# A change to a kernel

A Trainium2 kernel in Tile for eight cores. Each change is traced through the code before it is run; then its result is given, and at the end why.

## The inputs

From the reference program:

~~~python
kernel_name = 'mk_seq_postln_d1_jaxref_r4_20a0b9'
_drawn_inputs = setup_float32
def setup_float32(seed: int=0):
    np.random.seed(seed)
    _w = jnp.asarray
    def _L0_attn_setup():
        import jax, jax.numpy as jnp
        import numpy as np
        HIDDEN = 512
        KEY = 512
        EPS = 1e-05
        key = jax.random.key(0)
        k1, k2, k3 = jax.random.split(key, 3)
        B, S = (4, 512)
        x = jax.random.normal(k1, (B, S, HIDDEN), dtype=jnp.float32)
        bq = 1.0 / np.sqrt(HIDDEN)
        qkv = jax.random.uniform(k2, (HIDDEN, KEY * 3), minval=-bq, maxval=bq, dtype=jnp.float32)
        bo = 1.0 / np.sqrt(KEY)
        o_proj = jax.random.uniform(k3, (KEY, HIDDEN), minval=-bo, maxval=bo, dtype=jnp.float32)
        gamma = jnp.ones((HIDDEN,), dtype=jnp.float32)
        beta = jnp.zeros((HIDDEN,), dtype=jnp.float32)
        return {'x': x, 'qkv': qkv, 'o_proj': o_proj, 'gamma': gamma, 'beta': beta}
    _L0_attn_in = _L0_attn_setup()
    def _L0_ffn_setup():
        import jax, jax.numpy as jnp
        import numpy as np
        TOP_K = 2
        key = jax.random.key(0)
        ks = jax.random.split(key, 5)
        B, S, D, INTER, E = (4, 512, 512, 512, 8)
        x = jax.random.normal(ks[0], (B, S, D), dtype=jnp.float32)
        w1 = jax.random.normal(ks[1], (INTER, D), dtype=jnp.float32) * (1.0 / np.sqrt(D))
        w3 = jax.random.normal(ks[2], (INTER, INTER), dtype=jnp.float32) * (1.0 / np.sqrt(INTER))
        w2 = jax.random.normal(ks[3], (D, INTER), dtype=jnp.float32) * (1.0 / np.sqrt(INTER))
        wr = jax.random.normal(ks[4], (E, D), dtype=jnp.float32) * (1.0 / np.sqrt(D))
        return {'x': x, 'w1': w1, 'w3': w3, 'w2': w2, 'wr': wr}
    _L0_ffn_in = _L0_ffn_setup()
    _d = {'L0_attn_x': _L0_attn_in['x'], 'L0_attn_qkv': _L0_attn_in['qkv'], 'L0_attn_o_proj': _L0_attn_in['o_proj'], 'L0_attn_gamma': _L0_attn_in['gamma'], 'L0_attn_beta': _L0_attn_in['beta'], 'L0_ffn_w1': _L0_ffn_in['w1'], 'L0_ffn_w3': _L0_ffn_in['w3'], 'L0_ffn_w2': _L0_ffn_in['w2'], 'L0_ffn_wr': _L0_ffn_in['wr']}
    _x0 = _d['L0_attn_x']
    _d['L0_attn_x'] = jax.random.normal(jax.random.fold_in(jax.random.key(0), 1), (4, 2048, 512), dtype=_x0.dtype)
    del _x0
    return _d
def setup_float32(seed=0):
    import zlib
    import numpy as np
    out = dict(_drawn_inputs(seed))
    spreads = {'L0_attn_gamma': (1.0, 0.6), 'L0_attn_beta': (0.0, 0.504)}
    factors = {'L0_attn_qkv': 3.067, 'L0_attn_o_proj': 2.912, 'L0_ffn_w1': 8.0, 'L0_ffn_wr': 8.0}
    for name, (base, spread) in spreads.items():
        noise = np.random.default_rng([zlib.crc32(name.encode()), seed]).standard_normal(out[name].shape)
        drawn = base * np.exp(spread * noise) if base else spread * noise
        out[name] = jnp.asarray(drawn.astype(out[name].dtype))
    for name, factor in factors.items():
        out[name] = (out[name] * factor).astype(out[name].dtype)
    return out
def setup_inputs():
    return {k: jnp.asarray(v).astype(jnp.bfloat16) for k, v in setup_float32(0).items()}
~~~

## The kernel

This version passes the check below.

~~~python
import math
from contextlib import ExitStack
import numpy as np
import concourse.bass as bass
from concourse import masks, mybir
from concourse.libnrt import get_dma_mask_from_physical, logical_to_physical_core_id
F32 = mybir.dt.float32
BF16 = mybir.dt.bfloat16
ACT = mybir.ActivationFunctionType
ALU = mybir.AluOpType
AX = mybir.AxisListType
ENG = mybir.EngineType
P = 128
NS = 8
EPS = 1e-5
NEG = -1e30
CHIP = [list(range(8))]
def input_shard_spec():
    blk = ("hbm", ("core_a", "core_b"))
    return {
        "L0_attn_x": (("core_a", "core_b"), None, None),
        "L0_attn_o_proj": (None, "hbm"),
        "L0_ffn_w1": blk,
        "L0_ffn_w3": blk,
        "L0_ffn_w2": blk,
    }
def _mask_table():
    t = np.zeros((2, P, 2 * P), np.float32)
    s = np.arange(P)
    t[:, :, :P] = np.where(s[None, :] <= s[:, None], 0.0, NEG)
    t[0, :, P:] = NEG
    return t
def kernel(tc, ins, outs):
    nc = tc.nc
    out = outs[0]
    x = ins["L0_attn_x"]
    qkv, wo = ins["L0_attn_qkv"], ins["L0_attn_o_proj"]
    gam, bet = ins["L0_attn_gamma"], ins["L0_attn_beta"]
    w1, w3, w2, wr = (ins["L0_ffn_" + n] for n in ("w1", "w3", "w2", "wr"))
    isq = 1.0 / math.sqrt(512.0)
    table = nc.inline_tensor(_mask_table(), name="mask_table")
    with ExitStack() as st:
        const = st.enter_context(tc.sbuf_pool(name="const", bufs=1))
        wk = st.enter_context(tc.sbuf_pool(name="wk", bufs=2))
        sm = st.enter_context(tc.sbuf_pool(name="sm", bufs=8))
        wo_ = st.enter_context(tc.sbuf_pool(name="wo_", bufs=4))
        dr = st.enter_context(tc.tile_pool(name="dr", bufs=1, space=bass.MemoryType.DRAM))
        ps_s = st.enter_context(tc.psum_pool(name="ps_s", bufs=4))
        ps_t = st.enter_context(tc.psum_pool(name="ps_t", bufs=2))
        ps_m = st.enter_context(tc.psum_pool(name="ps_m", bufs=2))
        ident = const.tile([P, P], BF16, name="ident")
        masks.make_identity(nc, ident[:])
        g4 = const.tile([P, 4], BF16, name="g4")
        b4 = const.tile([P, 4], BF16, name="b4")
        par_sp = nc.sync.partition_id() % 2
        pid_pool = nc.gpsimd.partition_id()
        nhalf = const.tile([P, 4], F32, name="nhalf")
        nc.gpsimd.memset(nhalf[:], -0.5)
        wqk = const.tile([P, 4, 1024], BF16, name="wqk")
        qv = qkv.rearrange("(b p) n -> p b n", p=P)
        xs = const.tile([P, 16, 512], BF16, name="xs")
        xr = x[0].rearrange("(j two q) f -> two q j f", two=2, q=P)
        xd = xs[:].rearrange("p (j two) f -> p two j f", two=2)
        def xload(w, j0, n):
            sel = par_sp if w == 0 else 1 - par_sp
            nc.sync.dma_start(xd[:, w, j0:j0 + n, :],
                              xr[bass.ds(sel, 1), :, j0:j0 + n, :].rearrange("o q j f -> q (o j) f"))
        for c in range(0, 1024, 256):
            nc.scalar.dma_start(wqk[:, :, c:c + 256], qv[:, :, c:c + 256])
        xload(0, 0, 1)
        xload(1, 0, 1)
        nc.sync.dma_start(g4[:], gam.rearrange("(b p) -> p b", p=P))
        xload(0, 1, 1)
        xload(1, 1, 1)
        nc.sync.dma_start(b4[:], bet.rearrange("(b p) -> p b", p=P))
        xload(0, 2, 2)
        xload(1, 2, 2)
        wvn = const.tile([P, 512], BF16, name="wvn")
        nc.gpsimd.dma_start(wvn[:], qkv.rearrange("(b p) n -> b p n", p=P)[bass.ds(pid_pool // 2, 1), :, 1024:1536]
                            .rearrange("o p n -> p (o n)"))
        mask = const.tile([P, 2 * P], BF16, name="mask")
        nc.gpsimd.dma_start(mask[:], table[bass.ds(pid_pool % 2, 1)].rearrange("o p f -> p (o f)"))
        won = const.tile([P, 4, 256], BF16, name="won")
        nc.sync.dma_start(won[:], wo.rearrange("(b p) n -> p b n", p=P))
        wn = const.tile([P, 3, 2, P], BF16, name="wn")
        for k, w in enumerate((w1, w3, w2)):
            nc.sync.dma_start(wn[:, k], w.rearrange("(b p) n -> p b n", p=P))
        xload(0, 4, 2)
        xload(1, 4, 2)
        xload(0, 6, 2)
        xload(1, 6, 2)
        wrs = const.tile([8, 512], BF16, name="wrs")
        nc.sync.dma_start(wrs[:], wr[:, :])
        iota8 = const.tile([P, 8], F32, name="iota8")
        nc.gpsimd.iota(iota8[:], [[1, 8]], base=0, channel_multiplier=0,
                       allow_small_or_imprecise_dtypes=True)
        frecv = const.tile([P, 8, 32], F32, name="frecv")
        nc.gpsimd.memset(frecv[:], 0.0)
        gf = const.tile([P, 4], F32, name="gf")
        gs = const.tile([P, 4], F32, name="gs")
        wqT = const.tile([P, 4, 512], BF16, name="wqT")
        wkT = const.tile([P, 4, 512], BF16, name="wkT")
        mm = const.tile([P, 4, 512], BF16, name="mm")
        dsb = const.tile([P, 4], BF16, name="dsb")
        csb = const.tile([P, 4], F32, name="csb")
        zs = const.tile([P, 16, 512], BF16, name="zs")
        zT = const.tile([P, 4, 2048], BF16, name="zT")
        yT = const.tile([P, 4, 1024], BF16, name="yT")
        wsh = const.tile([P, 4, 256], BF16, name="wsh")
        wall = const.tile([P, 8, 4, 256], BF16, name="wall")
        wvT = const.tile([P, 4, P], BF16, name="wvT")
        bbc = const.tile([P, 4, P], BF16, name="bbc")
        bo = const.tile([P, 512], F32, name="bo")
        xb = const.tile([P, NS, 512], F32, name="xb")
        x1 = const.tile([P, NS, 512], BF16, name="x1")
        x1T = const.tile([P, 4, NS * P], BF16, name="x1T")
        ot = const.tile([P, NS, 512], BF16, name="ot")
        wrT = const.tile([P, 4, 8], BF16, name="wrT")
        gate = const.tile([P, NS, 8], BF16, name="gate")
        lgs = const.tile([P, NS, 8], F32, name="lgs")
        h1 = const.tile([P, 4, NS * P], BF16, name="h1")
        fs = const.tile([P, 32], F32, name="fs")
        recv = dr.tile([NS, 7, P, 512], BF16, name="recv")
        def wfull(k, b):
            return wall[:, 2 * b:2 * b + 2, k, :]
        def wcols(k, b, c):
            return wall[:, 2 * b + c // 2, k, (c % 2) * P:(c % 2 + 1) * P]
        def transpose512(dst, src):
            for c2 in range(2):
                pt = ps_t.tile([P, 2, 4, P], BF16, name="pt")
                for ci in range(2):
                    for b in range(4):
                        c = 2 * c2 + ci
                        nc.tensor.transpose(pt[:, ci, b, :], src[:, b, c * P:(c + 1) * P], ident[:])
                view = pt[:].rearrange("p a b q -> p a (b q)")
                if c2 == 0:
                    nc.scalar.copy(dst[:, 0:2, :], view)
                else:
                    nc.vector.tensor_copy(dst[:, 2:4, :], view)
        def fold_qk():
            for i in range(4):
                pm = ps_m.tile([P, 512], F32, name="pm")
                for k in range(4):
                    nc.tensor.matmul(pm[:], lhsT=wqT[:, k, i * P:(i + 1) * P], rhs=wkT[:, k, :],
                                     start=k == 0, stop=k == 3)
                nc.scalar.activation(mm[:, i, :], pm[:], ACT.Identity, scale=gs[:, i:i + 1])
        def fold_d():
            pd = ps_s.tile([P, 4], F32, name="s")
            for k in range(4):
                for i in range(4):
                    nc.tensor.matmul(pd[:, k:k + 1], lhsT=wqk[:, i, k * P:(k + 1) * P], rhs=b4[:, i:i + 1],
                                     start=i == 0, stop=i == 3)
            nc.vector.tensor_scalar(dsb[:], pd[:], isq, None, ALU.mult)
        def fold_c():
            pc = ps_s.tile([P, 4], F32, name="s")
            for j in range(4):
                for k in range(4):
                    nc.tensor.matmul(pc[:, j:j + 1], lhsT=wkT[:, k, j * P:(j + 1) * P], rhs=dsb[:, k:k + 1],
                                     start=k == 0, stop=k == 3)
            nc.vector.tensor_tensor(csb[:], pc[:], gf[:], ALU.mult)
        def prep_blocks():
            pt = ps_t.tile([P, 4, P], BF16, name="pt")
            for v in range(4):
                nc.tensor.transpose(pt[:, v, :], wvn[:, v * P:(v + 1) * P], ident[:])
            nc.scalar.copy(wvT[:], pt[:])
            pt = ps_t.tile([P, 3, 2, P], BF16, name="pt")
            for k in range(3):
                for b in range(2):
                    nc.tensor.transpose(pt[:, k, b, :], wn[:, k, b, :], ident[:])
            nc.scalar.copy(wsh[:, 1:4, :], pt[:].rearrange("p k b q -> p k (b q)"))
        def prep_wvo():
            pw = ps_m.tile([P, 256], F32, name="pm")
            for v in range(4):
                nc.tensor.matmul(pw[:], lhsT=wvT[:, v, :], rhs=won[:, v, :], start=v == 0, stop=v == 3)
            nc.vector.tensor_copy(wsh[:, 0, :], pw[:])
        mvs = {}
        def ln_stats(g):
            mv = sm.tile([P, 2, 2], F32, name="mv")
            rs = sm.tile([P, 2], F32, name="rs")
            for t in range(2):
                stt = sm.tile([P, 6], F32, name="stt")
                nc.vector.bn_stats(stt[:], xs[:, 2 * g + t, :])
                nc.vector.bn_aggr(mv[:, t, :], stt[:])
            nc.gpsimd.tensor_scalar(rs[:], mv[:, :, 1], EPS, None, ALU.add)
            nc.gpsimd.tensor_tensor(rs[:], rs[:], nhalf[:, 0:2], ALU.pow)
            mvs[g] = (mv, rs)
        def ln_z(g):
            mv, rs = mvs[g]
            for t in range(2):
                nc.vector.tensor_scalar(zs[:, 2 * g + t, :], xs[:, 2 * g + t, :], mv[:, t, 0:1], rs[:, t:t + 1],
                                        ALU.subtract, ALU.mult)
        def residual(j):
            nc.vector.scalar_tensor_tensor(xb[:, j, :], xs[:, 2 * j, :], 2.0, bo[:], ALU.mult, ALU.add)
        def z_transpose(j):
            pt = ps_t.tile([P, 4, 2, P], BF16, name="pt")
            for t in range(2):
                for b in range(4):
                    nc.tensor.transpose(pt[:, b, t, :], zs[:, 2 * j + t, b * P:(b + 1) * P], ident[:])
            nc.scalar.copy(zT[:, :, j * 256:(j + 1) * 256], pt[:].rearrange("p b t q -> p b (t q)"))
        def yproj(j0, n):
            for jb in range(4):
                py = ps_m.tile([P, n * P], F32, name="pm")
                for i in range(4):
                    rhs = zT[:, i, j0 * 256:(j0 + n) * 256].rearrange("p (j w q) -> p j w q", w=2, q=P)[:, :, 0, :]
                    nc.tensor.matmul(py[:], lhsT=mm[:, i, jb * P:(jb + 1) * P], rhs=rhs, start=i == 0, stop=i == 3)
                nc.scalar.activation(yT[:, jb, j0 * P:(j0 + n) * P], py[:], ACT.Identity,
                                     scale=gf[:, jb:jb + 1], bias=csb[:, jb:jb + 1])
        S = {}
        def scores(j, then=lambda: None):
            nk = (2 * j + 2) * P
            nch = (nk + 511) // 512
            mx = sm.tile([P, 4], F32, name="mx")
            ss = []
            for c in range(nch):
                lo, hi = c * 512, min(nk, c * 512 + 512)
                s = ps_s.tile([P, 512], F32, name="s")
                last = c == nch - 1
                for b in range(4):
                    nc.tensor.matmul(s[:, 0:hi - lo], lhsT=yT[:, b, j * P:(j + 1) * P], rhs=zT[:, b, lo:hi],
                                     start=b == 0, stop=b == 3 and not last)
                if last:
                    nc.tensor.matmul(s[:, hi - lo - 256:hi - lo], lhsT=ident[:], rhs=mask[:],
                                     start=False, stop=True)
                nc.vector.reduce_max(mx[:, c:c + 1], s[:, 0:hi - lo], axis=AX.X)
                ss.append((s, lo, hi))
                if c == 0:
                    then()
            S[j] = dict(ss=ss, mx=mx, nch=nch)
        def expo(j):
            d = S[j]
            nch = d["nch"]
            nm = sm.tile([P, 1], F32, name="nm")
            nc.vector.tensor_reduce(nm[:], d["mx"][:, 0:nch], axis=AX.X, op=ALU.max, negate=True)
            pr = wk.tile([P, 2048], BF16, name="pr")
            l4 = sm.tile([P, 4], F32, name="l4")
            for c, (s, lo, hi) in enumerate(d["ss"]):
                nc.scalar.activation(pr[:, lo:hi], s[:, 0:hi - lo], ACT.Exp, bias=nm[:], scale=1.0,
                                     accum_out=l4[:, c:c + 1])
            d.update(pr=pr, l4=l4)
        def ptrans(j):
            d = S[j]
            prT = wk.tile([P, 16, P], BF16, name="prT")
            nt = 2 * j + 2
            for t0 in range(0, nt, 8):
                n = min(8, nt - t0)
                pt = ps_t.tile([P, 8, P], BF16, name="pt")
                for t in range(n):
                    nc.tensor.transpose(pt[:, t, :], d["pr"][:, (t0 + t) * P:(t0 + t + 1) * P], ident[:])
                if t0 == 0:
                    nc.vector.tensor_copy(prT[:, t0:t0 + n, :], pt[:, 0:n, :])
                else:
                    nc.scalar.copy(prT[:, t0:t0 + n, :], pt[:, 0:n, :])
            d["prT"] = prT
        def av(j):
            d = S[j]
            nt = 2 * j + 2
            po = ps_m.tile([P, 4, P], F32, name="pm")
            for b in range(4):
                for t in range(nt):
                    nc.tensor.matmul(po[:, b, :], lhsT=zs[:, t, b * P:(b + 1) * P], rhs=d["prT"][:, t, :],
                                     start=t == 0, stop=t == nt - 1)
            ls = sm.tile([P, 1], F32, name="ls")
            nc.vector.reduce_sum(ls[:], d["l4"][:, 0:d["nch"]], axis=AX.X)
            ri = sm.tile([P, 1], F32, name="ri")
            nc.vector.reciprocal(ri[:], ls[:])
            oT = wo_.tile([P, 4, P], BF16, name="oT")
            nc.vector.tensor_tensor(oT[:], po[:], gf[:].unsqueeze(2).to_broadcast([P, 4, P]), ALU.mult)
            d.update(oT=oT, ri=ri)
        def wvo(j):
            d = S[j]
            pu = ps_m.tile([P, 512], F32, name="pm")
            for b in range(4):
                nc.tensor.matmul(pu[:], lhsT=d["oT"][:, b, :], rhs=wfull(0, b), start=b == 0, stop=b == 3)
            u = wo_.tile([P, 512], F32, name="u")
            nc.vector.scalar_tensor_tensor(u[:], pu[:], d["ri"][:], xb[:, j, :], ALU.mult, ALU.add)
            stt = sm.tile([P, 6], F32, name="stt")
            mv = sm.tile([P, 2], F32, name="mv2")
            nc.vector.bn_stats(stt[:], u[:])
            nc.vector.bn_aggr(mv[:], stt[:])
            rr = sm.tile([P, 2], F32, name="rr")
            nc.gpsimd.tensor_scalar(rr[:, 0:1], mv[:, 1:2], EPS, None, ALU.add)
            nc.gpsimd.tensor_scalar(rr[:, 1:2], mv[:, 1:2], 1.0 + EPS, EPS * EPS, ALU.mult, ALU.add)
            nc.gpsimd.tensor_tensor(rr[:], rr[:], nhalf[:, 0:2], ALU.pow)
            d.update(u=u, mv=mv, rr=rr)
        def norm_x(j):
            d = S[j]
            mv, rr, u = d["mv"], d["rr"], d["u"]
            nc.vector.tensor_scalar(x1[:, j, :], u[:], mv[:, 0:1], rr[:, 0:1], ALU.subtract, ALU.mult)
            nb = sm.tile([P, 1], F32, name="nb")
            nc.vector.tensor_scalar(nb[:], mv[:, 0:1], rr[:, 1:2], -1.0, ALU.mult, ALU.mult)
            d["nb"] = nb
        def norm_o(j):
            d = S[j]
            nc.scalar.activation(ot[:, j, :], d["u"][:], ACT.Identity, scale=d["rr"][:, 1:2], bias=d["nb"][:])
        def x1_transpose(j):
            pt = ps_t.tile([P, 4, P], BF16, name="pt")
            for b in range(4):
                nc.tensor.transpose(pt[:, b, :], x1[:, j, b * P:(b + 1) * P], ident[:])
            nc.vector.tensor_copy(x1T[:, :, j * P:(j + 1) * P], pt[:])
        def logits(g):
            pl = ps_m.tile([P, 4, 8], F32, name="pm")
            for t in range(4):
                j = 4 * g + t
                for b in range(4):
                    nc.tensor.matmul(pl[:, t, :], lhsT=x1T[:, b, j * P:(j + 1) * P], rhs=wrT[:, b, :],
                                     start=b == 0, stop=b == 3)
            nc.vector.tensor_copy(lgs[:, 4 * g:4 * g + 4, :], pl[:])
        def gates(g):
            js = slice(4 * g, 4 * g + 4)
            m8 = sm.tile([P, 4, 8], F32, name="m8")
            i8 = sm.tile([P, 4, 8], mybir.dt.uint32, name="i8")
            for t in range(4):
                nc.vector.max(m8[:, t, :], lgs[:, 4 * g + t, :])
                nc.vector.max_index(i8[:, t, :], m8[:, t, :], lgs[:, 4 * g + t, :])
            idf = sm.tile([P, 4, 2], F32, name="idf")
            nc.vector.tensor_copy(idf[:], i8[:, :, 0:2])
            df = sm.tile([P, 4], F32, name="df")
            nc.vector.tensor_tensor(df[:], m8[:, :, 0], m8[:, :, 1], ALU.subtract)
            th = sm.tile([P, 4], F32, name="th")
            nc.scalar.activation(th[:], df[:], ACT.Tanh, scale=0.5)
            gg = sm.tile([P, 4, 2], F32, name="gg")
            nc.vector.tensor_scalar(gg[:, :, 0], th[:], 0.5, 0.5, ALU.mult, ALU.add)
            nc.vector.tensor_scalar(gg[:, :, 1], th[:], -0.5, 0.5, ALU.mult, ALU.add)
            oh = sm.tile([P, 2, 4, 8], F32, name="oh")
            for k in range(2):
                nc.vector.tensor_tensor(oh[:, k], iota8[:].unsqueeze(1).to_broadcast([P, 4, 8]),
                                        idf[:, :, k:k + 1].to_broadcast([P, 4, 8]), ALU.is_equal)
                nc.vector.tensor_tensor(oh[:, k], oh[:, k], gg[:, :, k:k + 1].to_broadcast([P, 4, 8]), ALU.mult)
            nc.vector.tensor_tensor(gate[:, js, :], oh[:, 0], oh[:, 1], ALU.add)
        def ffn1(j0, n, ibs=range(4)):
            w = slice(j0 * P, (j0 + n) * P)
            for ib in ibs:
                ph = ps_s.tile([P, n * P], F32, name="s")
                for b in range(4):
                    nc.tensor.matmul(ph[:], lhsT=wcols(1, b, ib), rhs=x1T[:, b, w], start=b == 0, stop=b == 3)
                nc.scalar.activation(h1[:, ib, w], ph[:], ACT.Silu)
        def ffn2(j):
            ph = ps_s.tile([P, 512], F32, name="s")
            for b in range(4):
                nc.tensor.matmul(ph[:], lhsT=h1[:, b, j * P:(j + 1) * P], rhs=wfull(2, b),
                                 start=b == 0, stop=b == 3)
            h2 = wk.tile([P, 512], BF16, name="h2")
            nc.scalar.activation(h2[:], ph[:], ACT.Silu)
            S[j]["h2"] = h2
        facc = []
        def facc_add(j):
            if not facc:
                facc.append(ps_m.tile([P, 4, 8], F32, name="pm"))
            for b in range(4):
                nc.tensor.matmul(facc[0][:, b, :], lhsT=S[j]["h2"][:, b * P:(b + 1) * P], rhs=gate[:, j, :],
                                 start=j == 0 and b == 0, stop=j == NS - 1 and b == 3, skip_group_check=True)
        outr = out.rearrange("b (j two q) f -> b two j q f", two=2, q=P)
        def send(cc, arm, dst_ap, src_ap, sem):
            dst = logical_to_physical_core_id(arm.logical - arm.logical % 8)
            cc.remote_dma(dst_ap, src_ap, remote_sem=sem, pid=dst % 8, routing_id=arm.pa.rid,
                          dma_engine_mask=get_dma_mask_from_physical(arm.pa.phys, dst))
        def arrivals(arm):
            return sum(get_dma_mask_from_physical(logical_to_physical_core_id(arm.logical + r),
                                                  arm.pa.phys).bit_count() for r in range(1, 8))
        def gather(cc, j):
            for arm in tc.SwitchCoreId([ENG.Pool], n=128):
                me = arm.logical % 8
                if me:
                    if j < NS:
                        send(cc, arm, recv[j, me - 1], ot[:, j, :], cc.sems[j])
                    else:
                        send(cc, arm, frecv[:, me, :], fs[:], cc.sems[NS])
                    continue
                if j == 0:
                    cc.wait_entry_barrier(synchronizes=[recv[:], frecv[:]])
                    nc.gpsimd.dma_start(outr[0, 0, 0, 8:P], ot[8:P, 0, :])
                elif j < NS:
                    nc.gpsimd.dma_start(outr[0, 0, j], ot[:, j, :])
                if j > 0:
                    cc.wait_inc(cc.sems[j - 1], arrivals(arm), acquire=[recv[j - 1]])
                    nc.gpsimd.dma_start(outr[0, 1, j - 1], recv[j - 1, 0])
                    nc.gpsimd.dma_start(outr[1:4, :, j - 1], recv[j - 1, 1:7].rearrange("(b t) q f -> b t q f", t=2))
                if j == NS:
                    cc.wait_inc(cc.sems[NS], arrivals(arm), acquire=[frecv[:]])
        ordered = {ENG.PE, ENG.Activation, ENG.DVE, ENG.Pool}
        with tc.manual_schedule(engines=ordered):
            nc.scalar.activation(gs[:, 0:1], nhalf[:, 0:1], ACT.Exp)
            transpose512(wqT, wqk[:, :, 0:512])
            ln_stats(0)
            nc.vector.tensor_copy(gf[:], g4[:])
            nc.vector.tensor_scalar(gs[:], g4[:], isq, None, ALU.mult)
            transpose512(wkT, wqk[:, :, 512:1024])
            ln_stats(1)
            ln_z(0)
            fold_qk()
            ln_stats(2)
            ln_z(1)
            z_transpose(0)
            z_transpose(1)
            fold_d()
            ln_stats(3)
            ln_z(2)
            prep_blocks()
            fold_c()
            yproj(0, 2)
            ln_stats(4)
            ln_z(3)
            z_transpose(2)
            scores(0)
            expo(0)
            ln_stats(5)
            ln_z(4)
            scores(1)
            expo(1)
            z_transpose(3)
            prep_wvo()
            with tc.collective(replica_groups=CHIP, shared_outs=[wall[:]], sems=1) as cc:
                inc = cc.remote_dma_broadcast_einops(
                    wall[:].rearrange("p r k c -> p r (k c)"), wsh[:].rearrange("p k c -> p (k c)"),
                    remote_sem=cc.sems[0], repeat="R p f -> S p R f")
                cc.wait_inc(cc.sems[0], inc, acquire=[wall[:]])
            ptrans(0)
            ptrans(1)
            yproj(2, 2)
            ln_stats(6)
            av(0)
            z_transpose(4)
            scores(2)
            expo(2)
            ln_z(5)
            av(1)
            ptrans(2)
            z_transpose(5)
            scores(3)
            expo(3)
            ln_stats(7)
            av(2)
            yproj(4, 2)
            ln_z(6)
            ptrans(3)
            scores(4)
            expo(4)
            ln_z(7)
            z_transpose(6)
            av(3)
            ptr = ps_m.tile([P, 4, 8], BF16, name="pm")
            for b in range(4):
                nc.tensor.transpose(ptr[:, b, :], wrs[:, b * P:(b + 1) * P], ident[0:8, 0:8])
            nc.vector.tensor_copy(wrT[:], ptr[:])
            nc.vector.tensor_copy(bbc[:], b4[:].unsqueeze(2).to_broadcast([P, 4, P]))
            z_transpose(7)
            ptrans(4)
            pb = ps_m.tile([P, 512], F32, name="pm")
            for b in range(4):
                nc.tensor.matmul(pb[:], lhsT=bbc[:, b, :], rhs=wfull(0, b), start=b == 0, stop=b == 3)
            nc.vector.tensor_copy(bo[:], pb[:])
            residual(0)
            yproj(6, 2)
            residual(1)
            wvo(0)
            scores(5)
            expo(5)
            residual(2)
            with tc.collective(replica_groups=CHIP, shared_outs=[recv[:], frecv[:]], sems=NS + 1) as cc:
                norm_x(0)
                wvo(1)
                residual(3)
                av(4)
                norm_o(0)
                norm_x(1)
                x1_transpose(0)
                gather(cc, 0)
                ptrans(5)
                norm_o(1)
                wvo(2)
                residual(4)
                scores(6, then=lambda: norm_x(2))
                expo(6)
                wvo(3)
                av(5)
                norm_x(3)
                x1_transpose(1)
                gather(cc, 1)
                x1_transpose(2)
                ptrans(6)
                norm_o(2)
                wvo(4)
                gather(cc, 2)
                residual(5)
                scores(7, then=lambda: norm_x(4))
                expo(7)
                wvo(5)
                residual(6)
                residual(7)
                av(6)
                norm_x(5)
                x1_transpose(3)
                norm_o(3)
                x1_transpose(4)
                gather(cc, 3)
                ffn1(0, 4, (0, 1))
                x1_transpose(5)
                ptrans(7)
                norm_o(4)
                gather(cc, 4)
                logits(0)
                wvo(6)
                ffn1(0, 4, (2, 3))
                gates(0)
                norm_x(6)
                norm_o(5)
                gather(cc, 5)
                av(7)
                norm_o(6)
                x1_transpose(6)
                ffn2(0)
                gather(cc, 6)
                wvo(7)
                ffn2(1)
                facc_add(0)
                ffn1(4, 3)
                norm_x(7)
                facc_add(1)
                ffn2(2)
                norm_o(7)
                x1_transpose(7)
                facc_add(2)
                ffn2(3)
                logits(1)
                gather(cc, 7)
                facc_add(3)
                ffn1(7, 1)
                gates(1)
                for t in range(4, NS):
                    ffn2(t)
                    if t > 4:
                        facc_add(t - 1)
                facc_add(NS - 1)
                nc.vector.tensor_copy(fs[:], facc[0][:].rearrange("p b e -> p (b e)"))
                gather(cc, NS)
            nc.vector.tensor_copy(frecv[:, 0, :], fs[:])
            fsf = const.tile([P, 32], F32, name="fsf")
            fsum = const.tile([P, 32], BF16, name="fsum")
            nc.vector.tensor_reduce(fsf[:], frecv[:].rearrange("p r c -> p c r"), axis=AX.X, op=ALU.add)
            nc.vector.tensor_copy(fsum[:], fsf[:])
            pf = ps_s.tile([8, 512], F32, name="s")
            nc.tensor.matmul(pf[:], lhsT=ident[:, 0:8], rhs=x1[:, 0, :], start=True, stop=False)
            for b in range(4):
                nc.tensor.matmul(pf[:], lhsT=fsum[:, b * 8:(b + 1) * 8], rhs=wfull(3, b), start=False, stop=b == 3)
            st8 = const.tile([8, 6], F32, name="st8")
            mv8 = const.tile([8, 2], F32, name="mv8")
            r8 = const.tile([8, 1], F32, name="r8")
            nc.vector.bn_stats(st8[:], pf[:])
            nc.vector.bn_aggr(mv8[:], st8[:])
            nc.gpsimd.tensor_scalar(r8[:], mv8[:, 1:2], EPS, None, ALU.add)
            nc.gpsimd.tensor_tensor(r8[:], r8[:], nhalf[0:8, 0:1], ALU.pow)
            fo = const.tile([8, 512], BF16, name="fo")
            nc.vector.tensor_scalar(fo[:], pf[:], mv8[:, 0:1], r8[:], ALU.subtract, ALU.mult)
            nc.sync.dma_start(out[0, 0:8, :], fo[:])
~~~

## The check

Each version is built for the chip and then run in the instruction-level simulator with its race detector on. The run must end, and the outputs must be finite and agree with the reference within bounds. A version can fail by a data race, a semaphore race, a deadlock, NaN or inf, wrong values, a read of memory that it has not written, or a refusal by the build. The simulator fills memory that was never written with NaN and refuses most reads of bytes that still belong to an earlier tile. Tile gives a tile its slot at its first write; tiles of one tag take their slots in the order in which the code first writes them, while other ready work may be reordered; a deadlock over slots is found when the kernel is built.

## Change 1, to the kernel above

~~~diff
--- before.py
+++ after.py
@@ -119,7 +119,6 @@
         gate = const.tile([P, NS, 8], BF16, name="gate")
         lgs = const.tile([P, NS, 8], F32, name="lgs")
         h1 = const.tile([P, 4, NS * P], BF16, name="h1")
-        fs = const.tile([P, 32], F32, name="fs")
         recv = dr.tile([NS, 7, P, 512], BF16, name="recv")
         def wfull(k, b):
             return wall[:, 2 * b:2 * b + 2, k, :]
@@ -364,7 +363,7 @@
                     if j < NS:
                         send(cc, arm, recv[j, me - 1], ot[:, j, :], cc.sems[j])
                     else:
-                        send(cc, arm, frecv[:, me, :], fs[:], cc.sems[NS])
+                        send(cc, arm, frecv[:, me, :], frecv[:, 0, :], cc.sems[NS])
                     continue
                 if j == 0:
                     cc.wait_entry_barrier(synchronizes=[recv[:], frecv[:]])
@@ -404,10 +403,10 @@
             scores(0)
             expo(0)
             ln_stats(5)
-            ln_z(4)
+            z_transpose(3)
             scores(1)
             expo(1)
-            z_transpose(3)
+            ln_z(4)
             prep_wvo()
             with tc.collective(replica_groups=CHIP, shared_outs=[wall[:]], sems=1) as cc:
                 inc = cc.remote_dma_broadcast_einops(
@@ -415,96 +414,94 @@
                     remote_sem=cc.sems[0], repeat="R p f -> S p R f")
                 cc.wait_inc(cc.sems[0], inc, acquire=[wall[:]])
             ptrans(0)
+            yproj(2, 2)
             ptrans(1)
-            yproj(2, 2)
+            av(0)
             ln_stats(6)
-            av(0)
+            ln_z(5)
             z_transpose(4)
             scores(2)
             expo(2)
-            ln_z(5)
             av(1)
+            ln_stats(7)
+            ln_z(6)
+            z_transpose(5)
+            yproj(4, 2)
             ptrans(2)
-            z_transpose(5)
+            ln_z(7)
             scores(3)
             expo(3)
-            ln_stats(7)
+            z_transpose(6)
             av(2)
-            yproj(4, 2)
-            ln_z(6)
-            ptrans(3)
-            scores(4)
-            expo(4)
-            ln_z(7)
-            z_transpose(6)
-            av(3)
+            z_transpose(7)
             ptr = ps_m.tile([P, 4, 8], BF16, name="pm")
             for b in range(4):
                 nc.tensor.transpose(ptr[:, b, :], wrs[:, b * P:(b + 1) * P], ident[0:8, 0:8])
             nc.vector.tensor_copy(wrT[:], ptr[:])
             nc.vector.tensor_copy(bbc[:], b4[:].unsqueeze(2).to_broadcast([P, 4, P]))
-            z_transpose(7)
-            ptrans(4)
+            ptrans(3)
+            yproj(6, 2)
+            scores(4)
             pb = ps_m.tile([P, 512], F32, name="pm")
             for b in range(4):
                 nc.tensor.matmul(pb[:], lhsT=bbc[:, b, :], rhs=wfull(0, b), start=b == 0, stop=b == 3)
             nc.vector.tensor_copy(bo[:], pb[:])
+            expo(4)
             residual(0)
-            yproj(6, 2)
+            av(3)
             residual(1)
             wvo(0)
-            scores(5)
-            expo(5)
+            ptrans(4)
             residual(2)
+            norm_x(0)
             with tc.collective(replica_groups=CHIP, shared_outs=[recv[:], frecv[:]], sems=NS + 1) as cc:
-                norm_x(0)
                 wvo(1)
+                scores(5, then=lambda: norm_x(1))
+                norm_o(0)
+                gather(cc, 0)
+                wvo(2)
                 residual(3)
+                expo(5)
                 av(4)
-                norm_o(0)
-                norm_x(1)
+                norm_x(2)
                 x1_transpose(0)
-                gather(cc, 0)
-                ptrans(5)
                 norm_o(1)
-                wvo(2)
-                residual(4)
-                scores(6, then=lambda: norm_x(2))
-                expo(6)
-                wvo(3)
-                av(5)
-                norm_x(3)
                 x1_transpose(1)
                 gather(cc, 1)
+                ptrans(5)
+                wvo(3)
+                residual(4)
+                scores(6, then=lambda: norm_x(3))
+                wvo(4)
+                norm_o(2)
+                gather(cc, 2)
+                expo(6)
+                residual(5)
+                av(5)
+                norm_x(4)
                 x1_transpose(2)
+                norm_o(3)
+                x1_transpose(3)
+                gather(cc, 3)
                 ptrans(6)
-                norm_o(2)
-                wvo(4)
-                gather(cc, 2)
-                residual(5)
-                scores(7, then=lambda: norm_x(4))
+                wvo(5)
+                logits(0)
+                scores(7, then=lambda: norm_x(5))
+                norm_o(4)
                 expo(7)
-                wvo(5)
+                gather(cc, 4)
                 residual(6)
+                av(6)
                 residual(7)
-                av(6)
-                norm_x(5)
-                x1_transpose(3)
-                norm_o(3)
                 x1_transpose(4)
-                gather(cc, 3)
-                ffn1(0, 4, (0, 1))
                 x1_transpose(5)
                 ptrans(7)
-                norm_o(4)
-                gather(cc, 4)
-                logits(0)
                 wvo(6)
-                ffn1(0, 4, (2, 3))
-                gates(0)
-                norm_x(6)
                 norm_o(5)
                 gather(cc, 5)
+                ffn1(0, 4)
+                norm_x(6)
+                gates(0)
                 av(7)
                 norm_o(6)
                 x1_transpose(6)
@@ -512,32 +509,31 @@
                 gather(cc, 6)
                 wvo(7)
                 ffn2(1)
-                facc_add(0)
                 ffn1(4, 3)
                 norm_x(7)
+                facc_add(0)
+                ffn2(2)
                 facc_add(1)
-                ffn2(2)
                 norm_o(7)
                 x1_transpose(7)
-                facc_add(2)
                 ffn2(3)
                 logits(1)
                 gather(cc, 7)
+                ffn1(7, 1)
+                facc_add(2)
+                gates(1)
+                ffn2(4)
                 facc_add(3)
-                ffn1(7, 1)
-                gates(1)
-                for t in range(4, NS):
-                    ffn2(t)
-                    if t > 4:
-                        facc_add(t - 1)
-                facc_add(NS - 1)
-                nc.vector.tensor_copy(fs[:], facc[0][:].rearrange("p b e -> p (b e)"))
+                ffn2(5)
+                ffn2(6)
+                facc_add(4)
+                ffn2(7)
+                for t in range(5, NS):
+                    facc_add(t)
+                nc.vector.tensor_copy(frecv[:, 0, :], facc[0][:].rearrange("p b e -> p (b e)"))
                 gather(cc, NS)
-            nc.vector.tensor_copy(frecv[:, 0, :], fs[:])
-            fsf = const.tile([P, 32], F32, name="fsf")
             fsum = const.tile([P, 32], BF16, name="fsum")
-            nc.vector.tensor_reduce(fsf[:], frecv[:].rearrange("p r c -> p c r"), axis=AX.X, op=ALU.add)
-            nc.vector.tensor_copy(fsum[:], fsf[:])
+            nc.vector.tensor_reduce(fsum[:], frecv[:].rearrange("p r c -> p c r"), axis=AX.X, op=ALU.add)
             pf = ps_s.tile([8, 512], F32, name="s")
             nc.tensor.matmul(pf[:], lhsT=ident[:, 0:8], rhs=x1[:, 0, :], start=True, stop=False)
             for b in range(4):
~~~

### Trace

1. The diff, in order.
   - `fs` (const, [P, 32] F32) is removed. The final send now reads `frecv[:, 0, :]`; `cc.sems[NS]` is unchanged.
   - `z_transpose(3)` and `ln_z(4)` swap places: `zs`, `zT`, tag `pt`.
   - The middle block is reordered: `ptrans`, `yproj`, `av`, `ln_z`, `scores`, `expo`; tags `s`, `pm`, `pt`, `pr`, `prT`, `oT`.
   - `norm_x(0)` leaves the collective. Inside it, `wvo`, `scores`, `norm_x/o`, `x1_transpose` and `gather` move: tags `u`, `nb`, `rr`.
   - `ffn1(0, 4)` is no longer split.
   - The tail interleaves `ffn2` and `facc_add` differently: tag `h2` (wk, 2 slots).
   - `fs` becomes a copy into `frecv[:, 0, :]` inside the collective.
   - `fsf` and its copy go. `tensor_reduce` writes `fsum` (BF16) directly.

2. Do the moved producers still precede their consumers? `z_transpose(3)` reads zs[6:8], written by `ln_z(3)` above it. `yproj(2, 2)` reads zT of j = 2, 3, both transposed earlier. `ln_z(5)` follows `ln_stats(5)`. `ln_z(6)` comes after `ln_stats(6)`, and `ln_z(7)` after `ln_stats(7)`. `yproj(4, 2)` follows z_transpose(4) and (5). `yproj(6, 2)` follows (6) and (7). `scores(4)` reads zT columns 0..1279 (j 0..4) and yT block 4; both are written. `av(3)` reads zs 0..7. This group closes.

3. Softmax slots. `pr` and `prT` have two slots each.
   - expo(0), expo(1), ptrans(0), ptrans(1), av(0), expo(2): slot 0 of `pr` was freed by ptrans(0).
   - expo(3) follows ptrans(1). Later the order is expo(4), ptrans(4), expo(5), ptrans(5), expo(6), ptrans(6), expo(7), ptrans(7).
   - For `prT`, ptrans(2) follows av(0), ptrans(3) follows av(1), and ptrans(4) follows av(2). Each later one follows the av two back.

   No slot is awaited from a later instruction on the same engine.

4. Score banks, tag `s`, 4 slots. scores(4) has nk = 1280, so 3 chunks, and `pb` uses `pm`, so nothing takes a fourth `s` tile before expo(4). scores(5) has nk = 1536, 3 chunks, and expo(4) is already issued. scores(6) has nk = 1792, 4 chunks: all slots are held until expo(6), and between them stand only `wvo(4)` (tag `pm`), `norm_o(2)` and `gather(cc, 2)`. scores(7) also has 4, then `norm_o(4)` and expo(7). `ffn1(0, 4)` comes later. No cycle appears.

5. `then` hooks and norms. `scores(5, then=lambda: norm_x(1))` follows wvo(1); norm_x(3) inside scores(6) follows wvo(3); norm_x(5) inside scores(7) follows wvo(5). norm_o(j) needs `d["nb"]` from norm_x(j): norm_o(0) after norm_x(0), norm_o(4) after norm_x(4), norm_o(5) after the hook, norm_o(6) after norm_x(6). The dictionary keys exist each time.

6. `u` and `oT`, four slots each. u(4) takes the slot of u(0), whose last reader norm_o(0) is earlier. u(5) follows norm_o(1), u(6) norm_o(2), u(7) norm_o(3). oT(4) from av(4) follows wvo(0); oT(7) follows wvo(3). Small tags `mx`, `nm`, `l4`, `mv`, `rr` have 8 slots for 8 uses.

7. Residuals and bias. `bo` is copied before residual(0). residual(3) precedes wvo(3), residual(4) precedes wvo(4), residual(5) precedes wvo(5), and residual(6) and (7) precede wvo(6). `xb` is therefore written before every read.

8. Tail, `h2`. Is there a slot deadlock? The order is ffn2(0), ffn2(1), facc_add(0), ffn2(2), facc_add(1), ffn2(3), facc_add(2), ffn2(4), facc_add(3), ffn2(5), ffn2(6), facc_add(4), ffn2(7), then facc_add 5..7. h2(6) needs the slot of h2(4), whose reader facc_add(4) is written later. The slot is first written by ACT, not PE.
   - PE queue: matmuls of 5, matmuls of 6, facc 4, matmuls of 7, facc 5, facc 6, facc 7.
   - ACT queue: Silu 4, 5, 6, 7.
   - Silu 6 waits on facc 4. facc 4 waits on Silu 4 and on PE's matmuls of 6, which write an `s` tile from a tag of four slots.
   - Silu 7 waits on facc 5, which needs Silu 5. facc 6 needs Silu 6.

   The `s` tiles for ffn2(6) and ffn2(7) wait only for earlier Silu reads, four tiles back. The graph has no cycle, since facc 4 never waits for Silu 6. This is backpressure, with manual order kept per engine.

9. `facc` and `gate`. facc_add(0) sits after gates(0), and facc_add(4) after gates(1). The `pm` tile of facc is allocated after wvo(7); logits(1) then takes the other slot. `start=j == 0 and b == 0` is the first matmul of that bank, so the `has_written` clearing the Trainium skill's PSUM page describes happens once. Later columns overwrite where the bit is clear. The accumulation order 0..7 is preserved.

10. FFN and gates inputs. logits(0) needs x1T 0..3, and x1_transpose(3) precedes it. `ffn1(4, 3)` follows x1_transpose(6). logits(1) and `ffn1(7, 1)` follow x1_transpose(7). Closed.

11. Gather waits. On core 0, gather(j) waits `cc.sems[j - 1]`, raised by the other cores' gather(j - 1). Each core calls gather 0..8 in the same order, and ot[:, j, :] is written by norm_o(j) before each. Counts are untouched.

12. Does `frecv[:, 0, :]` as send source race? It is written by DVE from `facc` before gather(NS), and the Pool memset of all frecv is an ordinary earlier write to the same tile. Remote writes go to `frecv[:, me, :]` with me = 1..7 on core 0: with 32 F32 per row, bytes 128·me to 128·me + 127, disjoint from bytes 0..127. After the collective, only the reduce reads frecv. PSUM to SBUF on DVE is legal. How the collective treats a local write into a shared output is not printed; no overlapping byte appears.

13. The reduce: `nc.vector.tensor_reduce(fsum[:], frecv[:].rearrange("p r c -> p c r"), axis=AX.X, op=ALU.add)`, with `fsum = const.tile([P, 32], BF16, ...)`. This is an add reduction over 8 values with a 2-byte output. The removed form accumulated into `fsf` (F32) and rounded in a separate `tensor_copy`. Numerically the Trainium skill's Vector engine page gives FP32 internal compute, so one rounding at the end would yield nearly the same values. The chip permits it, and values are no danger.

14. Is it a danger to the build? The stated refusals include low-precision accumulation. Other additive reductions write F32: `reduce_sum(ls[:], ...)` into F32, `accum_out=l4` F32, and matmul groups into F32 PSUM. The BF16 output in `gate` is `tensor_tensor`, a two-operand add rather than an accumulation over an axis; `reduce_max` and the negated max do not accumulate. The new line is the only summing reduction into BF16, and no printed scope around it permits low precision. It is exactly the described case and is met while the code is being traced, before any scheduling.

15. Weighing. The reorderings, the slot pressure on `h2` and the new send source all close. The ranking is headed by the BF16 `tensor_reduce` with add, which the build meets on every schedule. Second, much weaker, is the local write to shared `frecv`. The forecast is a refusal by the build on the low-precision reduction; the residual doubt is whether that check covers this call.

Verdict before the run: the build refuses it (chance of passing: 14 in 100).

### Result

The version was refused by the build.

~~~text
ValueError: Not accumulating in float32! This might be a precision bug. Fix or silence `with nc.allow_low_precision(reason=...):`
~~~

## Trying a fix

Step 14 found this fault: "Not accumulating in float32!" is met by `tensor_reduce` with `ALU.add` into the BF16 `fsum`. The repair has to sum the 8 rows into an F32 tile and round it to BF16 in a separate copy. No other printed sum reduction writes BF16.

~~~diff
--- before.py
+++ after.py
@@ -534,5 +534,7 @@
                 gather(cc, NS)
             fsum = const.tile([P, 32], BF16, name="fsum")
-            nc.vector.tensor_reduce(fsum[:], frecv[:].rearrange("p r c -> p c r"), axis=AX.X, op=ALU.add)
+            fsf = const.tile([P, 32], F32, name="fsf")
+            nc.vector.tensor_reduce(fsf[:], frecv[:].rearrange("p r c -> p c r"), axis=AX.X, op=ALU.add)
+            nc.vector.tensor_copy(fsum[:], fsf[:])
             pf = ps_s.tile([8, 512], F32, name="s")
             nc.tensor.matmul(pf[:], lhsT=ident[:, 0:8], rhs=x1[:, 0, :], start=True, stop=False)
~~~

The reduction now writes F32, so the message has no line left to meet, and the copy is a plain cast. `fsf` takes 128 bytes per partition, as much as the removed `fs`. The refusal came before scheduling, so it may hide a fault of the reordered tail, where `ffn2(6)` is written before `facc_add(4)`, or of the local write into the shared `frecv`. Both appear closed, so a pass is likely. Chance of passing: 83 in 100.

The patched version passed the check.

The run confirms that an F32 sum followed by a BF16 copy satisfies the check, and that nothing in the reordered tail or the shared `frecv` fails behind it; the patched version was not run on a chip. The patch cures the fault for the check. It gives up one part of the change, the merged reduction. "The repair has to" is too strong: the message also offers to "silence" it.

## Why change 1 failed

The rule comes from the builder's message: a `tensor_reduce` with `ALU.add` must have an F32 output unless low precision is allowed around it. Before the change `fsf` met that rule, and the rounding stood in a `tensor_copy`, which sums nothing. The Vector engine page gives FP32 internal compute, so the merged form would also round the sum when it is stored; the check goes by the output's dtype.

On a chip. The build refuses this version, so no program exists and nothing reaches a chip.

The trace in hindsight. The forecast was right, and by the true cause: step 13 isolated the BF16 reduction and step 14 decided it.

Step 14 is false in "The stated refusals include low-precision accumulation": the check as printed speaks only of a refusal by the build and names no such rule. The message is the first printed text that states it, so the step reached the right answer without printed support for the rule.

In step 11's "On core 0, gather(j) waits", `cc.wait_inc` without `block_collective=True` itself executes nothing; this core's later reads and writes of `recv[j - 1]`, the buffer named in `acquire=`, do the waiting, the two `nc.gpsimd.dma_start` reads inside gather(j) first.

The patched version keeps the `h2` order of step 8 and the `frecv[:, 0, :]` source of step 12, so both doubts are settled for the simulator. Step 12 left the collective's treatment of that local write open because it is not printed.

To carry over. When a change merges an F32 reduction and its rounding copy into one instruction, check the dtype of the reduction's output: outside `nc.allow_low_precision`, the build refuses an `ALU.add` `tensor_reduce` into BF16, even where the stored value would be sound. Sum into F32 and round in a separate copy.
